# A change to a kernel

A Trainium2 kernel in raw Bass. Each change is traced through the code before it is run; then its result is given, and at the end why.

## The kernel

This version passes the check below. Parts that the changes do not touch are left out, as marked.

~~~python
from contextlib import ExitStack
import numpy as np
import concourse.bass as bass
from concourse import mybir
F32 = mybir.dt.float32
F32R = mybir.dt.float32r
BF16 = mybir.dt.bfloat16
ALU = mybir.AluOpType
ACT = mybir.ActivationFunctionType
AX_X = mybir.AxisListType.X
P = 128
ROUND = 12582912.0
WHOLE = 8388608.0
LN_EPS = 1e-5
# ... lines 15 to 21 stand in the diff
        self.sem, self.per = sem, per
        self.base = self.n = 0
        self.round = None
# ... lines 25 to 30 left out
    def link(self, eng, ins):
        self.n += 1
        ins.then_inc(self.sem, 1)
        done = self.n if self.round is None else self.round * self.per + (self.base + self.n)
        eng.wait_ge(self.sem, done)
def xattn_ffn_kernel(nc, A, x3_dram, out):
    B, T, D = A["x"].shape
    S = A["ctx"].shape[2]
    INNER = A["wq0"].shape[1]
    F = A["f0w1T"].shape[1]
    H = 16
    DH0 = INNER // H
    DH1 = D // H
    DC = D // P
    IC = INNER // P
    FC = F // P
    KT = 3
    SK = S // KT
    SE = S + S % 2
    HT = 4
    assert SK * KT == S and SK <= P and IC == 8 and FC == 8 and DC == 2 and HT * T <= 512
    CH = 4
    NCH = B // CH
    CW = CH * T
    assert NCH * CH == B and CW <= 512
# ... lines 56 to 62 stand in the diff
        def sem(name):
            return ctx.enter_context(nc.semaphore(name))
        ps = ctx.enter_context(nc.psum_tensor("ps", [P, 4, 512], F32))
        pt = ctx.enter_context(nc.psum_tensor("pt", [P, 2, 512], F32))
        pa = ctx.enter_context(nc.psum_tensor("pa", [P, 2, 512], F32))
        pt_b0, pt_b1 = (pt[:, n, :].bitcast(BF16) for n in range(2))
# ... lines 69 to 76 stand in the diff
        ropq = sb("ropq", [T, 2, DH1])
        ropk = sb("ropk", [SK, KT, 2, DH1])
        nwq = sb("nwq", [T, 2, DH1])
        nwk = sb("nwk", [SK, 2, DH1])
        with nc.sbuf_tensor("last_weights", [P, 2, DC * INNER], F32) as wqo0:
            pass
        wq0 = sb("wq0", [P, DC, INNER])
        wo0_hi = sb("wo0_hi", [P, IC, D], F32R)
        with nc.sbuf_tensor("w3", [P, 2, DC * F], F32) as w3_room:
            pass
        w3 = [w3_room[:, n, :] for n in range(2)]
        wk0 = [sb(f"wk0_{n}", [P, DC, INNER], F32R) for n in ("hi", "lo")]
        wv0 = [sb(f"wv0_{n}", [P, DC, INNER], F32R) for n in ("hi", "lo")]
        wkv1 = [sb(f"wkv1_{n}", [P, DC, 2 * D], F32R) for n in ("hi", "lo")]
# ... lines 91 to 102 left out
        with nc.sbuf_tensor("stage", [P, 2, 2048], F32) as stage_room:
            pass
        stage = [stage_room[:, n, :] for n in range(2)]
        oT_lo = sb("oT_lo", [P, IC, T], F32R)
        spare = sb("spare", [P, 2048 - IC * T])
        wo0_lo = sb("wo0_lo", [P, IC, D], F32R)
        xin = sb("xin", [T, D])
        xbo = sb("xbo", [T, D])
# ... lines 111 to 125 stand in the diff
        prob_rings = [prob_first[:, :, :], f1w_room[0:T, 0:4 * S].rearrange("p (h s) -> p h s", h=4)]
        def prob(p, n):
            return prob_rings[p % 4 // 2][:, 2 * (p % 2) + n, :]
        probT = sb("probT", [SK, 8, KT, T])
        def flat(t, dt=F32):
            names = "abcde"[: len(t.shape) - 1]
            v = t[:] if len(names) == 1 else t[:].rearrange(f"p {' '.join(names)} -> p ({' '.join(names)})")
            return v.bitcast(dt)
        with nc.sbuf_tensor("hq3_room", [P, IC * T], F32) as hq3_room:
# ... lines 135 to 145 left out
        st = sb("st", [T, 4, 8])
        am = sb("am", [T, 8])
# ... lines 148 to 165 stand in the diff
        mr = sb("mr", [T, B, 2])
        mx3 = sb("mx3", [T, B])
        t8 = sb("t8", [P, 16, FC])
        wnat = [flat(wqo0, BF16)[:, n * DC * F:(n + 1) * DC * F] for n in range(2)]
        xqT3 = flat(wqo0, BF16)[:, 0:NCH * DC * CW].rearrange("p (c d n) -> p c d n", c=NCH, d=DC)
        scaled = flat(prob_first)[:, 0:CH * D].rearrange("p (c d) -> p c d", c=CH)
# ... lines 172 to 183 left out
        dg2 = flat(z)[:, 2 * B:2 * B + 2 * D].rearrange("p (n d) -> p n d", n=2)
        names = (
            "const_in wk0_in wv0_in wkv1_in f0w1_in f0w2_in late_in w_hi w_lo ident_ready zeros_ready "
            "wsum_ready wsum_done w_quant wo0_in wo0_hi wo0_lo f1w1_in f1w2_in "
            "x_in ctx_in cT_hi cT_lo k0_ready k0_sb v0_ready v0_sb var0 rstd0 xn0_ready xT0_ready xT0_sb "
            "q0_ready q0_sb xbo_ready scores maxed exped recip normed pT pT_even pT_odd pv o_sb o_lo wo_ready x1_ready "
# ... lines 190 to 196 stand in the diff
        s = {n: sem(n) for n in names}
        block = ctx.enter_context(nc.Block())
# ... lines 199 to 217 left out
        def _(sp):
            def load_w(dst, src, name):
                sp.dma_start(dst, src).then_inc(s[name], 16)
            def load_ctx(k):
                sp.dma_start(craw[:], A["ctx"][k].rearrange("(c p) s -> p c s", p=P)).then_inc(s["ctx_in"], 16)
            def load_x(k):
                sp.dma_start(xin[:], A["x"][k]).then_inc(s["x_in"], 16)
            load_w(ident[:], A["ident"], "ident_ready")
            load_ctx(0)
# ... lines 227 to 233 stand in the diff
            load_w(wq0[:], A["wq0"].rearrange("(c p) n -> p c n", p=P), "const_in")
            sp.wait_ge(s["w_lo"], 1)
            load_w(stage[0][:, 0:DC * 2 * D], A["wkv1"].rearrange("(c p) n -> p c n", p=P), "wkv1_in")
            sp.wait_ge(s["w_lo"], 2)
# ... lines 238 to 242 left out
            sp.wait_ge(s["w_lo"], 3)
            load_w(stage[0], A["f0w2T"].rearrange("(c p) n -> p c n", p=P), "f0w2_in")
            sp.wait_ge(s["w_quant"], 1)
            load_w(stage[1], A["wo0"].rearrange("(c p) n -> p c n", p=P), "wo0_in")
            def next_inputs(k):
                sp.wait_ge(s["cT_lo"], k)
                load_ctx(k)
                sp.wait_ge(s["xn0_ready"], k)
                sp.wait_ge(s["xbo_ready"], k)
                load_x(k)
            def store_rows(b):
                sp.wait_ge(s["x3_ready"], b + 2)
                sp.dma_start(x3_dram[b], x3[:]).then_inc(s["x3_out"], 16)
# ... lines 256 to 259 left out
            sp.wait_ge(s["k0_ready"], B * IC)
# ... lines 261 to 264 left out
            def load_rows(first, end, name):
                sp.dma_start(x3_all[:, first:end, :], x3_rows[:, first:end, :]).then_inc(s[name], 16)
# ... lines 267 to 273 stand in the diff
            load_rows(B - CH, B, "x3_last")
            out_rows = out.rearrange("(c n) t d -> c t n d", n=CH)
            with sp.Fori(0, NCH) as c:
                for n in range(2):
                    sp.wait_ge(s["o3_sum"], c * 2 + (n + 3))
                    sp.dma_start(out_rows[c][:, 2 * n:2 * n + 2, :], outc[:, 2 * n:2 * n + 2, :])\
                        .then_inc(s[("o3_low", "o3_high")[n]], 16)
            sp.wait_ge(s["o3_low"], 16 * NCH + 16)
            sp.wait_ge(s["o3_high"], 16 * NCH + 16)
        @block.tensor
        def _(pe):
# ... lines 285 to 289 left out
            def k0_proj(k, pieces, loop):
                for j in pieces:
                    if j == 2 and loop:
                        pe.wait_ge(s["x3_ready"], k)
                    if j >= 4:
                        pe.wait_ge(s["k0_sb"], k * IC + (j - 3))
# ... lines 296 to 299 left out
            def v0_proj(k, pieces):
                for i in pieces:
                    if i < 3:
                        pe.wait_ge(s["k0_sb"], k * IC + (i + 5))
# ... lines 304 to 306 left out
            def v0_terms(i, first=0, end=len(TERMS)):
                t, half = i // 2, i % 2
                return exact3(v0_bank(i), lambda l, c: cT[l][:, c, t * SK:(t + 1) * SK],
                              lambda r, c: wv0[r][:, c, half * 512:(half + 1) * 512], first, end)
            def x0_transpose(k):
                pe.wait_ge(s["k0_sb"], k * IC + IC)
# ... lines 313 to 316 left out
            def q0_proj(k, g, heads=range(HT)):
                pe.wait_ge(s["v0_sb"], k * 6 + (g + 1))
                pe.wait_ge(s["xT0_sb"], k + 1)
                for j in heads:
                    for c in range(DC):
                        last = pe.matmul(ps[:, g + 1, j * T:(j + 1) * T],
                                         wq0[:, c, (HT * g + j) * P:(HT * g + j + 1) * P], xn0T[:, c, :], start=(c == 0), stop=(c == DC - 1))
                if HT - 1 in heads:
                    last.then_inc(s["q0_ready"], 1)
            def scores(i, part, b):
# ... lines 327 to 341 stand in the diff
                    pe.wait_ge(s["pT_even"], at(i, part, b))
                    pe.wait_ge(s["pT_odd"], at(i, part, b))
                    pe.wait_ge(s["normed"], 2 * at(i, part, b) + 2)
                    pe.matmul(pt[:, 0, 511:512], identb[0:64, :], identb[0:64, 0:1], start=True, stop=True)
                    for n in range(2):
                        for t in range(KT):
# ... lines 348 to 390 left out
            def wo1_product(b):
# ... lines 392 to 394 left out
                last.then_inc(s["wo1_ready"], 1)
            def wo0_product(b, half):
                pe.wait_ge(s["o_sb"], b * 3 + (half + 1))
                if half == 0:
                    pe.wait_ge(s["o_lo"], b * 2 + 1)
                for o, w in ((oT, wo0_lo), (oT, wo0_hi), (oT_lo, wo0_hi)):
                    if half == 1 and o is oT_lo:
                        pe.wait_ge(s["o_lo"], b * 2 + 2)
                    for j in range(HT * half, HT * half + HT):
                        last = pe.matmul(pa[0:T, 0, 0:D], o[:, j, :], w[:, j, :], start=(j == 0 and w is wo0_lo),
                                         stop=(j == IC - 1 and o is oT_lo))
                if half == 1:
# ... lines 407 to 419 stand in the diff
                        scores(i + AHEAD, part, b)
                    if part == MIDDLE and i == 0:
# ... lines 422 to 459 left out
            def rest(b, last_batch):
                values0(G - 1, MIDDLE, b - 1)
                if not last_batch:
                    pe.wait_ge(s["kv1_sb"], b * KT + KT)
# ... lines 464 to 468 left out
                if not last_batch:
                    k0_terms(0, 4).then_inc(s["k0_ready"], 1)
                    k0_proj(b + 1, range(1, 4), True)
                    pe.wait_ge(s["k0_sb"], b * IC + (IC + 1))
# ... lines 473 to 478 left out
                pe.matmul(pa[:, 1, 0:T], ones[0:T, :], diag[:], start=True, stop=True).then_inc(s["rb_ready"], 1)
# ... lines 480 to 488 left out
                if not last_batch:
                    k0_proj(b + 1, [5, 6, 7], True)
                    v0_proj(b + 1, [0, 1])
                    pe.wait_ge(s["k0_sb"], b * IC + (IC + 7))
# ... lines 493 to 504 left out
                for j in range(FC):
                    if j % HT == 0:
                        pe.wait_ge(s["hq_ready"], b * 2 + (j // HT + 1))
                    last = pe.transpose((pt_b0, pt_b1)[j // HT][:, (j % HT) * T:(j % HT + 1) * T],
                                        hq[:, j * P:(j + 1) * P], identb[0:T, 0:T])
# ... lines 510 to 520 stand in the diff
                    last = pe.matmul(pt[0:T, 0, 0:D], hqT[:, j, :], f0w2[:, j, :], start=(j == 0), stop=(j == FC - 1))
                last.then_inc(s["ffn_ready"], 1)
# ... lines 523 to 528 stand in the diff
                    last = pe.transpose(pt[:, 0, c * T:(c + 1) * T], xn[:, c * P:(c + 1) * P], ident[0:T, 0:T])
# ... lines 530 to 536 stand in the diff
                last.then_inc(s["q1_ready"], 1)
                if not last_batch:
                    v0_terms(4, 0, 2)
# ... lines 540 to 542 left out
                    v0_terms(4, 2).then_inc(s["v0_ready"], 1)
                else:
                    query_turn(b, 0)
# ... lines 546 to 551 stand in the diff
            def weight_sum(n):
                pe.wait_ge(s["wsum_ready"], n + 1)
                pe.matmul(pt[:, 0, n:n + 1], ones[:], wmean[:, n:n + 1], start=True, stop=True)\
# ... lines 555 to 558 left out
            k0_proj(0, range(IC), False)
            pe.wait_ge(s["w_lo"], 2)
            v0_proj(0, range(2))
            pe.wait_ge(s["zeros_ready"], 1)
# ... lines 563 to 569 stand in the diff
            v0_proj(0, [4, 5])
            weight_sum(1)
            pe.wait_ge(s["late_in"], 64)
            pe.wait_ge(s["w_quant"], 1)
            pe.wait_ge(s["w_lo"], 3)
            pe.wait_ge(s["k0_sb"], IC)
# ... lines 576 to 586 left out
            for n in range(2):
                pe.wait_ge(s["dve_end"], n + 2)
                if n == 1:
                    pe.wait_ge(s["x3_ready"], B + 1)
# ... lines 591 to 597 left out
            pe.transpose(pt[0:1, 0, 0:T], t8[0:T, 0, 0:1], ident[0:T, 0:T]).then_inc(s["g_ready"], 1)
# ... lines 599 to 626 left out
            pe.transpose(pt[0:1, 0, 0:P], t8[:, 2, 0:1], ident[:]).then_inc(s["g_ready"], 1)
# ... lines 628 to 661 left out
        def _(act):
            def copy(dst, src):
                return act.activation(dst, src, ACT.Copy)
            def ctx_hi(k):
                act.wait_ge(s["ctx_in"], k * 16 + 16)
                copy(cT[0][:, :, 0:S], craw[:]).then_inc(s["cT_hi"], 1)
            def k0_copy(k, pieces):
                for j in pieces:
                    act.wait_ge(s["k0_ready"], k * IC + (j + 1))
                    copy(kT0[:, j, 0:S], ps[:, (j + 1) % 4, 0:S]).then_inc(s["k0_sb"], 1)
            def x0_copy(k):
                act.wait_ge(s["xT0_ready"], k + 1)
                copy(xn0T[:], ps[:, 0, 0:DC * T].rearrange("p (c t) -> p c t", c=DC)).then_inc(s["xT0_sb"], 1)
# ... lines 675 to 689 left out
            def exps(i, part, b):
                layer, p = pair_of(i, part)
# ... lines 692 to 694 left out
                for n in range(2):
                    g = layer * H + 2 * p + n
                    ins = act.activation(prob(i, n), ps[0:T, 2 * (i % 2) + n, 0:S], ACT.Exp, bias=nmx[:, g:g + 1],
                                         accum_out=rsum[:, g:g + 1])
                ins.then_inc(s["exped"], 1)
            def kv1_copy(b, t):
                act.wait_ge(s["kv1_ready"], b * KT + (t + 1))
# ... lines 702 to 705 left out
            def attention(part, b):
                count = G if part == MIDDLE else PAIRS
                k = 0 if part == OPENING else b + 1
                for i in range(count):
                    if part == OPENING and i == 5:
                        act.wait_ge(s["wo0_in"], 16)
                        copy(wo0_hi[:], stage[1].rearrange("p (c n) -> p c n", c=IC)).then_inc(s["wo0_hi"], 1)
# ... lines 713 to 730 left out
                    kv1_copy(k, 2)
                else:
# ... lines 733 to 741 stand in the diff
            def rest(b, last_batch):
                if not last_batch:
                    ctx_hi(b + 1)
                act.wait_ge(s["pv"], at(G, MIDDLE, b - 1))
                copy(oT[:, HT:IC, :], pa[:, 1, 0:HT * T].rearrange("p (j t) -> p j t", j=HT)).then_inc(s["o_sb"], 1)
                if not last_batch:
                    k0_copy(b + 1, range(0, 4))
                act.wait_ge(s["xqT_ready"], b + 1)
                copy(xqT[:], pt_b0[:, 0:DC * T].rearrange("p (c t) -> p c t", c=DC)).then_inc(s["xqT_sb"], 1)
                act.wait_ge(s["rb_ready"], b + 1)
                copy(rb[:], pa[:, 1, 0:T]).then_inc(s["rb_sb"], 1)
                if not last_batch:
                    k0_copy(b + 1, [4])
                for j in range(FC):
                    if j % HT == 0:
                        act.wait_ge(s["h_sb"], b * 2 + (j // HT + 1))
                    act.activation(z[:, j, :], hp[:, j, 0:T], ACT.Identity, bias=convb[:, j:j + 1],
                                   scale=convw[:, j, 0:1]).then_inc(s["conv0"], 1)
                if not last_batch:
                    k0_copy(b + 1, [5, 6])
                for n in range(2):
                    act.wait_ge(s["conv_ready"], b * 2 + (n + 1))
                    act.activation(th[:, HT * n:HT * n + HT, :], z[:, HT * n:HT * n + HT, :], ACT.Tanh, scale=0.5)\
                        .then_inc(s["tanh_ready"], 1)
                    if n == 0 and not last_batch:
                        k0_copy(b + 1, [7])
# ... lines 768 to 773 stand in the diff
                    v0_copy(b + 1, [2])
                for n, bank in enumerate((pt_b0, pt_b1)):
# ... lines 776 to 784 stand in the diff
                copy(xn2T[:], pt[:, 0, 0:DC * T].rearrange("p (c t) -> p c t", c=DC)).then_inc(s["xn2T_sb"], 1)
                if not last_batch:
                    exps(0, MIDDLE, b)
                act.wait_ge(s["q1_read"], b + 1)
                act.activation(qsq, pa[0:T, 0, 0:D], ACT.Square, scale=st[:, 2, 2:3]).then_inc(s["q1_sq"], 1)
                if not last_batch:
# ... lines 791 to 796 left out
            for n, (dst, src, arrived) in enumerate(((wk0, stage[0], "wk0_in"), (wv0, stage[1], "wv0_in"))):
                act.wait_ge(s[arrived], 16)
                copy(flat(dst[0], F32R), src).then_inc(s["w_hi"], 1)
# ... lines 800 to 805 left out
            copy(flat(wkv1[0], F32R), stage[0][:, 0:DC * 2 * D]).then_inc(s["w_hi"], 1)
# ... lines 807 to 818 left out
            for n, w in enumerate((f1w1, f1w2)):
                for c in range(DC):
                    act.wait_ge(s["wT_ready"], 2 * n + c + 1)
                    src = ps[:, 2 * n + c, :].bitcast(BF16)
                    if n == 0:
                        copy(w[:, c, :], src).then_inc(s["wT_sb"], 1)
# ... lines 825 to 827 left out
            def centre(c):
                for n in range(CH):
                    row = x3_all[:, bass.ds(c * CH + n, 1), :].rearrange("p a d -> p (a d)")
                    act.activation(x3n[:, n, :], row, ACT.Relu,
                                   bias=row_scale[:, 1, bass.ds(c * CH + n, 1)],
                                   scale=row_scale[:, 0, bass.ds(c * CH + n, 1)]).then_inc(s["xn3_ready"], 1)
# ... lines 834 to 850 left out
            def relu(c, i):
# ... lines 852 to 855 left out
                for f in range(2):
                    n = 2 * i + f
                    act.activation(hrel[u % 4][:, f, :], hidden_b[u % 2][:, f, :], ACT.Relu,
                                   bias=t8[:, 5, n:n + 1], scale=t8[:, 4, n:n + 1]).then_inc(s["hB_relu"], 1)
# ... lines 860 to 862 left out
            copy(row2[:], pa[0:T, 0:2, 0:D]).then_inc(s["row_sb"], 1)
# ... lines 864 to 867 left out
        def _(dve):
            step = Steps(s["dve_steps"], DVE_STEPS)
            def link(ins):
                step.link(dve, ins)
            def q0_copy(k, g):
                dve.wait_ge(s["q0_ready"], k * 2 + (g + 1))
                dve.tensor_scalar(q0[:, HT * g:HT * g + HT, :],
                                  ps[:, g + 1, 0:HT * T].rearrange("p (j t) -> p j t", j=HT),
                                  DH0 ** -0.5, None, ALU.mult).then_inc(s["q0_sb"], 1)
# ... lines 877 to 898 left out
            def row_max(i, part, b):
                layer, p = pair_of(i, part)
# ... lines 901 to 905 left out
            def row_sum(i, part, b):
                layer, p = pair_of(i, part)
                g = layer * H + 2 * p
                dve.wait_ge(s["exped"], at(i + 1, part, b))
# ... lines 910 to 928 stand in the diff
                dve.tensor_tensor(oT_lo[:, part, :], pa[:, half, 0:HT * T].rearrange("p (j t) -> p j t", j=HT),
                                  oT[:, part, :].bitcast(F32), ALU.subtract).then_inc(s["o_lo"], 1)
            def k1_squares(b, t):
                dve.wait_ge(s["kv1_sb"], b * KT + (t + 1))
                dve.tensor_reduce(krs[:, 0, t * H:(t + 1) * H], k1a[:, t, :].rearrange("p (h e) -> p h e", e=DH1),
                                  AX_X, ALU.add).then_inc(s["k1_sq"], 1)
# ... lines 935 to 942 left out
            def ternary(n, part):
# ... lines 944 to 957 left out
                elif part == 4:
                    link(dve.tensor_scalar(w, w, ROUND, 1.0, ALU.subtract, ALU.min))
                    dve.tensor_scalar(flat((f0w1, f0w2)[n], BF16), w, -1.0, None, ALU.max).then_inc(s["w_quant"], 1)
            def x3_step(n, b):
                if n == 0:
                    dve.wait_ge(s["wo1_ready"], b + 1)
                    dve.wait_ge(s["x3_out"], b * 16 + 16)
                    dve.tensor_tensor(x3[:], ps[0:T, 3, 0:D], x2[:], ALU.add).then_inc(s["x3_ready"], 1)
                elif n == 1:
                    dve.wait_ge(s["x3_ready"], b + 2)
# ... lines 968 to 975 left out
            def attention(part, b):
# ... lines 977 to 993 left out
                if part == OPENING:
                    dve.wait_ge(s["wo0_hi"], 1)
                    dve.tensor_tensor(wo0_lo[:], stage[1].rearrange("p (c n) -> p c n", c=IC), wo0_hi[:].bitcast(F32),
                                      ALU.subtract).then_inc(s["wo0_lo"], 1)
# ... lines 998 to 1002 left out
                if part != CLOSING:
                    k1_squares(k, 2)
                    dve.wait_ge(s["k1_sq"], k * KT + KT)
                    dve.tensor_scalar(krs[:, 1, :], krs[:, 0, :], 1.0 / DH1, RMS_EPS, ALU.mult, ALU.add)\
                        .then_inc(s["k1_var"], 1)
# ... lines 1008 to 1010 left out
            def scales(n, part):
                w, rows, width = ((w3[0], FC, D), (w3[1], DC, F))[n]
# ... lines 1013 to 1022 left out
                else:
                    dve.tensor_scalar(wnat[n], w, ROUND, ROUND, ALU.add, ALU.subtract).then_inc(s["dve_end"], 1)
            def rest(b, last_batch):
# ... lines 1026 to 1036 left out
                dve.tensor_tensor(x1[:], pa[0:T, 0, 0:D], xbo[:], ALU.add).then_inc(s["x1_ready"], 1)
# ... lines 1038 to 1042 left out
                dve.tensor_scalar(diag[:], ident[0:T, 0:T], am[:, 2:3], None, ALU.mult).then_inc(s["diag_ready"], 1)
# ... lines 1044 to 1047 left out
                for n in range(2):
                    dve.wait_ge(s["h_ready"], b * 2 + (n + 1))
                    dve.tensor_tensor(hp[:, HT * n:HT * n + HT, 1:T + 1],
                                      pt[:, n, 0:HT * T].rearrange("p (j t) -> p j t", j=HT),
                                      rb[:].unsqueeze(1).to_broadcast([P, HT, T]), ALU.mult).then_inc(s["h_sb"], 1)
                dve.wait_ge(s["h_sb"], b * 2 + 2)
                for n in range(2):
                    for tap in (1, 2):
                        for j in range(HT * n, HT * n + HT):
                            if tap == 1:
                                dve.wait_ge(s["conv0"], b * FC + (j + 1))
                            ins = dve.scalar_tensor_tensor(z[:, j, :], hp[:, j, tap:tap + T], convw[:, j, tap:tap + 1],
# ... lines 1060 to 1062 left out
                        else:
                            ins.then_inc(s["conv_ready"], 1)
                for n in range(2):
                    dve.wait_ge(s["tanh_ready"], b * 2 + (n + 1))
                    half = slice(HT * n * T, (HT * n + HT) * T)
                    dve.scalar_tensor_tensor(flat(th)[:, half], flat(th)[:, half], 1.0, flat(z)[:, half], ALU.add,
                                             ALU.mult).then_inc(s["y_ready"], 1)
                for n, m in ((0, 3), (1, 6)):
                    dve.wait_ge(s["yT_ready"], b * 2 + (n + 1))
                    ins = dve.tensor_reduce(am[:, m:m + 1], pa[0:T, n, :], AX_X, ALU.max, apply_absolute_value=True)
                    if n == 0:
                        link(ins)
                        ins = dve.tensor_scalar(am[:, m:m + 1], am[:, m:m + 1], 2 * A8_EPS, None, ALU.max)
# ... lines 1076 to 1079 left out
                lo, hi = slice(0, F // 2), slice(F // 2, F)
                link(dve.tensor_scalar(hr[:, lo], pa[0:T, 0, :], am[:, 4:5], ROUND, ALU.mult, ALU.add))
                dve.tensor_scalar(hq[:, lo], hr[:, lo], ROUND, 127.0, ALU.subtract, ALU.min).then_inc(s["hq_ready"], 1)
                dve.wait_ge(s["hr_ready"], b + 1)
                dve.tensor_scalar(hq[:, hi], hr[:, hi], ROUND, ROUND, ALU.add, ALU.subtract).then_inc(s["hq_ready"], 1)
# ... lines 1085 to 1095 left out
                dve.tensor_scalar(xn[:], x2[:], st[:, 2, 0:1], None, ALU.subtract).then_inc(s["xn2_ready"], 1)
# ... lines 1097 to 1110 left out
                dve.tensor_tensor(xr[:].rearrange("p (h o e) -> p h o e", h=H, o=2), q[:, :, ::-1, :],
                                  sin.to_broadcast([T, H, 2, DH1 // 2]), ALU.mult).then_inc(s["q1_read"], 1)
# ... lines 1113 to 1129 left out
            dve.memset(x3[:], 0.0).then_inc(s["x3_out"], 16)
            dve.memset(xr[:], 0.0).then_inc(s["x3_ready"], 1)
# ... lines 1132 to 1142 left out
            dve.tensor_tensor(flat(wk0[1], F32R), stage[0], flat(wk0[0]), ALU.subtract).then_inc(s["w_lo"], 1)
            dve.wait_ge(s["w_hi"], 2)
            dve.tensor_tensor(flat(wv0[1], F32R), stage[1], flat(wv0[0]), ALU.subtract).then_inc(s["w_lo"], 1)
            dve.wait_ge(s["x_in"], 16)
            moments(xin[:], 0, 0)
# ... lines 1148 to 1154 stand in the diff
            dve.wait_ge(s["w_hi"], 3)
            dve.tensor_tensor(flat(wkv1[1], F32R), stage[0][:, 0:DC * 2 * D], flat(wkv1[0]), ALU.subtract)\
# ... lines 1157 to 1181 left out
            dve.tensor_scalar(mr[:, B - 1:B, 1], mr[:, B - 1:B, 1], LN_EPS, None, ALU.add).then_inc(s["dve_end"], 1)
# ... lines 1183 to 1220 left out
            def round_rows(c):
                dve.wait_ge(s["xn3_ready"], c * CH + CH)
                dve.tensor_scalar(xq3, x3n, ROUND, ROUND, ALU.add, ALU.subtract).then_inc(s["xq3_ready"], 1)
# ... lines 1224 to 1263 left out
            def scale_out(c, n):
# ... lines 1265 to 1267 left out
                dve.tensor_tensor(scaled[:, 2 * n:2 * n + 2, :], (pt, pa)[n][0:T, :, 0:D],
                                  row2[:, 0:1, :].to_broadcast([T, 2, D]), ALU.mult).then_inc(s["o3_scaled"], 1)
# ... lines 1270 to 1287 left out
        def _(pool):
            step = Steps(s["pool_steps"], POOL_STEPS)
# ... lines 1290 to 1297 left out
            def add_bias(k):
                pool.wait_ge(s["x_in"], k * 16 + 16)
                pool.tensor_tensor(xbo[:], xin[:], bo[:], ALU.add).then_inc(s["xbo_ready"], 1)
            def attention(part, b, first, end):
                for i in range(first, end):
                    layer, p = pair_of(i, part)
# ... lines 1304 to 1308 left out
            def rest(b, last_batch):
                step.begin(b)
                def heads(t, e=slice(None)):
                    return t.rearrange("p (h e) -> p h e", e=DH1)[:, :, e]
                lo, hi = slice(0, DH1 // 2), slice(DH1 // 2, DH1)
                for t in range(KT):
                    if t == KT - 1 and not last_batch:
                        ctx_lo(b + 1)
                    pool.wait_ge(s["k1_sq"], b * KT + (t + 1))
                    pool.tensor_tensor(heads(k1b[:, t, :]), heads(k1[:, t, :]),
                                       ropk[:, t, 0:1, :].to_broadcast([SK, H, DH1]), ALU.mult)
                    for e, o in ((lo, hi), (hi, lo)):
                        ins = pool.tensor_tensor(heads(k1a[:, t, :], e), heads(k1[:, t, :], o),
# ... lines 1322 to 1324 left out
                if not last_batch:
                    inverse_root(0, b + 1)
                inverse_root(1, b)
                pool.wait_ge(s["k1_var"], b + 1)
                step.link(pool, pool.tensor_tensor(krs[:, 2, :], krs[:, 1, :], nhalf[0:SK, :], ALU.pow))
# ... lines 1330 to 1344 stand in the diff
                    pool.tensor_tensor(qrs[:, 2, heads], qrs[:, 1, heads], nhalf[0:T, 0:8], ALU.pow)\
                        .then_inc(s["q1_rstd"], 1)
                if not last_batch:
# ... lines 1348 to 1350 left out
                query_root(1)
                attention(part, b, 0 if last_batch else 1, PAIRS if last_batch else G)
# ... lines 1353 to 1359 stand in the diff
                rest(b, False)
                step.end()
# ... lines 1362 to 1368 left out
            with pool.Fori(0, NCH) as c:
                for n in range(2):
                    half = slice(2 * n, 2 * n + 2)
                    pool.wait_ge(s["o3_sum"], c * 2 + (n + 1))
                    pool.tensor_tensor(x3n[:, half, :], x3_all[:, bass.ds(c * CH + 2 * n, 2), :],
                                       row2[:, 1:2, :].to_broadcast([T, 2, D]), ALU.add).then_inc(s["x3b_ready"], 1)
# ... lines 1375 to 1385 left out
def kernel(x, ctx_1024, L0_xattn_Wq, L0_xattn_Wk, L0_xattn_Wv, L0_xattn_Wo, L0_xattn_bo, L0_ffn_w1, L0_ffn_conv_w,
# ... lines 1387 to 1390 left out
    B, T, D = x.shape
    S = ctx_1024.shape[1]
    F = L0_ffn_w1.shape[0]
    H, KT = 16, 3
    DH0, DH1 = L0_xattn_Wq.shape[1] // H, D // H
    f = np.float32
    rows = np.arange(P)
# ... lines 1398 to 1404 left out
    ropk = _rope_table(1000.0, np.arange(S), DH1).reshape(KT, S // KT, 2, DH1).swapaxes(0, 1)
    arrays = {
# ... lines 1407 to 1409 left out
        "f0w1T": np.asarray(L0_ffn_w1).T, "f0w2T": np.asarray(L0_ffn_w2).T,
        "convw": columns(np.asarray(L0_ffn_conv_w)[:, 0, :]), "convb": columns(L0_ffn_conv_b),
        "wkv1": np.concatenate([np.asarray(L1_xattn_Wk).T, np.asarray(L1_xattn_Wv).T], 1),
        "wq1": np.asarray(L1_xattn_Wq).T, "wo1": np.asarray(L1_xattn_Wo).T,
        "nwq": norm_rows(L1_xattn_q_norm_w, T), "nwk": norm_rows(L1_xattn_k_norm_w, S // KT),
# ... lines 1415 to 1421 stand in the diff
    for name, a in arrays.items():
        a = np.ascontiguousarray(a)
# ... lines 1424 to 1430 left out
~~~

## The check

Each version is built for the chip and then run in the instruction-level simulator with its race detector on. The run must end, and the outputs must be finite and agree with the reference within bounds. A version can fail by a data race, a semaphore race, a deadlock, NaN or inf, wrong values, a read of memory that it has not written, or a refusal by the build. The simulator fills memory that was never written with NaN and refuses most reads of bytes that still belong to an earlier tile. The race detector takes semaphore waits and drains, with what follows from them, as order. Queue order serves between TensorE's matmuls and transposes, except in the row-tile case below; on another engine it does not order a compute instruction's write after an earlier compute instruction's read, whatever the distance. It also counts as data races, when nothing orders them, two engines on one PSUM bank and 32-partition quadrant, reads included; two matmuls from different row tiles of one tiling mode into one bank and quadrant; and two Pool instructions in which different Q7 cores both read or both write the same 16 partitions, the cores being counted from each operand's start partition. A wait on an engine's compute instruction covers its earlier compute instructions. Most reads of SBUF or PSUM bytes last written under another tensor's name are refused, padding included.

## Change 1, to the kernel above

~~~diff
--- before.py
+++ after.py
@@ -15,7 +15,7 @@
 RMS_EPS = 1e-6
 A8_EPS = 1e-5
 U8_EPS = 1e-8
-DVE_STEPS = 21
+DVE_STEPS = 25
 POOL_STEPS = 7
 class Steps:
     def __init__(self, sem, per):
@@ -56,7 +56,7 @@
     assert B * D <= IC * SE + KT * INNER + 3 * KT * D and NCH * DC * CW <= 4 * DC * INNER
     G = H
     PAIRS = H // 2
-    HEADS1 = [8 * c + n for c in range(DC) for n in (0, 4, 2, 6, 1, 5, 3, 7)]
+    HEADS1 = [8 * c + n for c in range(DC) for n in (0, 2, 4, 6, 1, 3, 5, 7)]
     with ExitStack() as ctx:
         def sb(name, shape, dt=F32):
             return ctx.enter_context(nc.sbuf_tensor(name, shape, dt))
@@ -69,8 +69,8 @@
         pa_b0 = pa[:, 0, :].bitcast(BF16)
         ident = sb("ident", [P, P])
         identb = sb("identb", [P, P], BF16)
+        identr = sb("identr", [P, P], F32R)
         ones = sb("ones", [P, P])
-        mask1 = sb("mask1", [P, 4])
         nhalf = sb("nhalf", [P, KT * H])
         lneps = sb("lneps", [P, 1])
         bo = sb("bo", [T, D])
@@ -111,15 +111,21 @@
         craw = sb("craw", [P, DC, S])
         cT = [sb(f"cT_{n}", [P, DC, SE], F32R) for n in ("hi", "lo")]
         k0_size, v0_size, k1_size = IC * SE, KT * INNER, KT * D
-        room = sb("room", [P, k0_size + v0_size + 3 * k1_size])
+        with nc.sbuf_tensor("room", [P, k0_size + v0_size + 3 * k1_size], F32) as room:
+            pass
+        kv0_room = sb("kv0_room", [P, k0_size + v0_size])
+        k1x = sb("k1x", [SK, KT, H, 2, DH1], F32R)
+        k1b_room = sb("k1b_room", [P, k1_size])
         kT0 = room[:, 0:k0_size].rearrange("p (c s) -> p c s", c=IC)
         v0 = room[:, k0_size:k0_size + v0_size].rearrange("p (k n) -> p k n", k=KT)
         k1, k1a, k1b = (room[0:SK, k0_size + v0_size + n * k1_size:k0_size + v0_size + (n + 1) * k1_size]
                         .rearrange("p (k d) -> p k d", k=KT) for n in range(3))
         x3_all = room[0:T, 0:B * D].rearrange("p (b d) -> p b d", b=B)
         EARLY = min((k0_size + v0_size) // D, B - CH - 1)
-        q0_room = sb("q0", [P, 2 * IC * T])
-        q0 = q0_room[:, 0:IC * T].rearrange("p (j t) -> p j t", j=IC)
+        with nc.sbuf_tensor("q0_room", [P, 2 * IC * T], F32) as q0_room:
+            pass
+        q0 = sb("q0", [P, IC, T])
+        qx = sb("qx", [P, 2, HT, T], F32R)
         xn0T = sb("xn0T", [P, DC, T])
         xn2T = sb("xn2T", [P, DC, T])
         prob_first = sb("prob", [T, 4, S])
@@ -148,18 +154,20 @@
         diag = sb("diag", [T, T])
         rb = sb("rb", [P, T])
         hp = sb("hp", [P, FC, T + 2])
-        z = sb("z", [P, FC, T])
-        th = sb("th", [P, FC, T])
-        hr = sb("hr", [T, F])
+        with nc.sbuf_tensor("z", [P, FC, T], F32) as z, nc.sbuf_tensor("th", [P, FC, T], F32) as th:
+            pass
+        kx = sb("kx", [P, HT, SE], F32R)
+        gate_back = sb("gate_back", [P, 2 * FC * T - HT * SE])
+        with nc.sbuf_tensor("hr", [T, F], F32) as hr:
+            pass
+        q1x = sb("q1x", [T, 2, H, 2, DH1], F32R)
         hq = sb("hq", [T, F], BF16)
         hqT = sb("hqT", [P, FC, T], BF16)
         krs = sb("krs", [SK, 3, KT * H])
-        qsq = hr[:, 0:D]
+        qsq = flat(hq, F32)[:, 0:D]
         q1b = sb("q1b", [T, D])
         qrs = sb("qrs", [T, 3, H])
-        kT1 = sb("kT1", [P, DC, S])
         v1 = sb("v1", [SK, KT, H // 2, 4, DH1])
-        q1 = q0_room[:, IC * T:IC * T + DC * 4 * T].rearrange("p (c m t) -> p c m t", c=DC, m=4)
         nmx = sb("nmx", [T, 2 * H])
         rsum = sb("rsum", [T, 2 * H])
         rinv = sb("rinv", [T, 2 * H])
@@ -190,7 +198,7 @@
             "var1 rstd1 xq_ready diag_ready xqT_ready rb_ready xqT_sb rb_sb kv1_ready kv1_sb h_ready h_sb conv0 "
             "conv_ready tanh_ready y_ready yT_ready am_ready hr_ready hq_ready hqT_ready hqT_sb ffn_ready x2_ready "
             "var2 rstd2 xn2_ready xn2T_ready xn2T_sb q1_ready q1_sq q1_var q1_rstd q1_read q1_rope q1_norm q1T_ready q1_sb q1_sb_act "
-            "k1_sq k1_var k1_rope k1T_ready k1T_sb wo1_ready x3_ready x3_out dve_steps pool_steps "
+            "k1_sq k1_var k1_norm k1_hi k1_pad k1_rope k1T_ready k1T_sb wo1_ready x3_ready x3_out dve_steps pool_steps "
             "dve_end wT_ready wT_sb rstd3 g_ready g_used x3_in x3_last scales3 xn3_ready xq3_ready xq3T_ready xq3T_sb hA_ready "
             "hA_max row_ready row_sb hB_ready hB_relu hB_q o3_ready o3_scaled x3b_ready o3_sum o3_low o3_high"
         ).split()
@@ -227,7 +235,7 @@
             load_x(0)
             load_w(stage[0], A["wk0"].rearrange("(c p) n -> p c n", p=P), "wk0_in")
             load_w(stage[1], A["wv0"].rearrange("(c p) n -> p c n", p=P), "wv0_in")
-            small = [(mask1, "mask1"), (bo, "bo"), (ropq, "ropq"), (ropk, "ropk"), (nwq, "nwq"),
+            small = [(bo, "bo"), (ropq, "ropq"), (ropk, "ropk"), (nwq, "nwq"),
                      (nwk, "nwk"), (convw, "convw"), (convb, "convb")]
             for dst, name in small:
                 load_w(dst[:], A[name], "const_in")
@@ -267,7 +275,7 @@
             sp.wait_ge(s["x3_out"], 16 * (B - 1) + 16)
             sp.wait_ge(s["pv"], at(0, CLOSING, B - 1))
             load_rows(0, EARLY, "x3_in")
-            sp.wait_ge(s["k1T_ready"], B * DC)
+            sp.wait_ge(s["k1T_ready"], B * HT)
             load_rows(EARLY, B - CH, "x3_in")
             store_rows(B - 1)
             sp.wait_ge(s["x3_out"], 16 * B + 16)
@@ -327,15 +335,18 @@
                 layer, p = pair_of(i, part)
                 if part != OPENING or i >= 2:
                     pe.wait_ge(s["exped"], at(i - 1, part, b))
-                for n in range(2):
-                    if layer == 0:
+                if layer == 0:
+                    for n in range(2):
                         r = DH0 * n
-                        q, k = q0[r:r + DH0, p, :], kT0[r:r + DH0, p, 0:S]
-                    else:
-                        h = HEADS1[2 * p + n]
-                        r = 64 * (h % 8 // 4)
-                        q, k = q1[r:r + 64, h // 8, h % 4, :], kT1[r:r + 64, h // 8, :]
-                    last = pe.matmul(ps[0:T, 2 * (i % 2) + n, 0:S], q, k, start=True, stop=True)
+                        last = pe.matmul(ps[0:T, 2 * (i % 2) + n, 0:S], q0[r:r + DH0, p, :], kT0[r:r + DH0, p, 0:S],
+                                         start=True, stop=True)
+                else:
+                    for x in range(2):
+                        for n in range(2):
+                            h = HEADS1[2 * p + n]
+                            r = 32 * (h % 4)
+                            last = pe.matmul(ps[0:T, 2 * (i % 2) + n, 0:SE], qx[r:r + 32, x, h // 4, :],
+                                             kx[r:r + 32, h // 4, :], start=(x == 0), stop=(x == 1))
                 last.then_inc(s["scores"], 1)
             def turn(i, part, b):
                 if by_rows(i, part):
@@ -407,13 +418,27 @@
                     last.then_inc(s["wo_ready"], 1)
             def query_turn(b, c):
                 pe.wait_ge(s["q1_norm"], b * DC + (c + 1))
-                pe.transpose(pa[:, 1, c * T:(c + 1) * T], q1b[:, c * P:(c + 1) * P], ident[0:T, 0:T])\
-                    .then_inc(s["q1T_ready"], 1)
+                if c == 1:
+                    pe.wait_ge(s["q1_sb"], b + 1)
+                for x in range(2):
+                    for g in range(2):
+                        heads = q1x[:, x, 8 * c + 4 * g:8 * c + 4 * g + 4, :, :].rearrange("p h y e -> p (h y e)")
+                        last = pe.matmul(pa[:, 1, (2 * x + g) * T:(2 * x + g + 1) * T], heads, identr[0:T, 0:T],
+                                         start=True, stop=True)
+                last.then_inc(s["q1T_ready"], 1)
+            def keys_turn(b, tiles):
+                for g in tiles:
+                    for t in range(KT):
+                        last = pe.matmul(pa[:, g % 2, t * (SK + 1):(t + 1) * (SK + 1)],
+                                         k1x[:, t, 4 * g:4 * g + 4, :, :].rearrange("p h x e -> p (h x e)"),
+                                         identr[0:SK, 0:SK + 1], start=True, stop=True)
+                    last.then_inc(s["k1T_ready"], 1)
             def attention(part, b):
                 count = G if part == MIDDLE else PAIRS
                 for i in range(count):
                     if part == MIDDLE and pair_of(i + AHEAD, part) == (1, 0):
                         pe.wait_ge(s["q1_sb"], b + 1)
+                        pe.wait_ge(s["k1_pad"], b + 1)
                     if part != OPENING and pair_of(i + AHEAD, part) == (1, HT):
                         pe.wait_ge(s["q1_sb_act"], b + 1)
                     if i + AHEAD < count:
@@ -510,11 +535,7 @@
                     if j % HT == HT - 1:
                         last.then_inc(s["hqT_ready"], 1)
                 pe.wait_ge(s["k1_rope"], b + 1)
-                for c in range(DC):
-                    for t in range(KT):
-                        last = pe.transpose(pa[:, c, t * SK:(t + 1) * SK], k1b[:, t, c * P:(c + 1) * P],
-                                            ident[0:SK, 0:SK])
-                    last.then_inc(s["k1T_ready"], 1)
+                keys_turn(b, range(2))
                 for j in range(FC):
                     if j % HT == 0:
                         pe.wait_ge(s["hqT_sb"], b * 2 + (j // HT + 1))
@@ -523,6 +544,9 @@
                 if not last_batch:
                     pe.wait_ge(s["q0_sb"], b * 2 + 3)
                     scores(0, MIDDLE, b)
+                pe.wait_ge(s["k1T_sb"], b * HT + 2)
+                keys_turn(b, range(2, HT))
+                if not last_batch:
                     v0_proj(b + 1, [3])
                 pe.wait_ge(s["xn2_ready"], b + 1)
                 for c in range(DC):
@@ -530,7 +554,7 @@
                 last.then_inc(s["xn2T_ready"], 1)
                 if not last_batch:
                     q0_proj(b + 1, 1, range(1, HT))
-                pe.wait_ge(s["k1T_sb"], b * DC + DC)
+                pe.wait_ge(s["k1T_sb"], b * HT + HT)
                 pe.wait_ge(s["xn2T_sb"], b + 1)
                 for c in range(DC):
                     last = pe.matmul(pa[0:T, 0, 0:D], xn2T[:, c, :], wq1[:, c, :], start=(c == 0), stop=(c == DC - 1))
@@ -546,6 +570,7 @@
                     pe.wait_ge(s["q1_sb"], b + 1)
                     query_turn(b, 1)
                     pe.wait_ge(s["x3_ready"], b + 1)
+                    pe.wait_ge(s["k1_pad"], b + 1)
                     pe.wait_ge(s["q1_sb"], b + 1)
                     for i in range(AHEAD):
                         scores(i, CLOSING, b)
@@ -563,7 +588,7 @@
             weight_sum(0)
             x0_transpose(0)
             v0_proj(0, [2])
-            pe.wait_ge(s["const_in"], 144)
+            pe.wait_ge(s["const_in"], 128)
             q0_proj(0, 0)
             v0_proj(0, [3])
             q0_proj(0, 1)
@@ -733,9 +758,8 @@
                     o1_copy(part, b)
             def query_copies(b):
                 act.wait_ge(s["q1T_ready"], b * DC + DC)
-                for m in range(4):
-                    ins = act.activation(q1[:, 1, m, :], pa[:, 1, T:2 * T], ACT.Copy, scale=mask1[:, m:m + 1])
-                ins.then_inc(s["q1_sb_act"], 1)
+                copy(qx[:, :, 2:4, :], pa[:, 1, 0:4 * T].rearrange("p (x g t) -> p x g t", x=2, g=2))\
+                    .then_inc(s["q1_sb_act"], 1)
             def o1_copy(part, b):
                 act.wait_ge(s["pv"], at(PAIRS + (LEAD if part == MIDDLE else 0), part, b))
                 copy(oT1[:], pa[:, 1, 0:DC * T].rearrange("p (j t) -> p j t", j=DC)).then_inc(s["o_sb"], 1)
@@ -768,6 +792,8 @@
                 if not last_batch:
                     v0_copy(b + 1, [0, 1])
                     x0_copy(b + 1)
+                act.wait_ge(s["k1_norm"], b + 1)
+                copy(k1x[:, :, :, 0, :], k1b.rearrange("p k (h e) -> p k h e", e=DH1)).then_inc(s["k1_hi"], 1)
                 act.wait_ge(s["am_ready"], b + 1)
                 act.activation(hr[:, F // 2:F], pa[0:T, 1, :], ACT.Copy, scale=am[:, 4:5]).then_inc(s["hr_ready"], 1)
                 if not last_batch:
@@ -776,9 +802,10 @@
                     act.wait_ge(s["hqT_ready"], b * 2 + (n + 1))
                     copy(hqT[:, HT * n:HT * n + HT, :], bank[:, 0:HT * T].rearrange("p (c t) -> p c t", c=HT))\
                         .then_inc(s["hqT_sb"], 1)
-                for c in range(DC):
-                    act.wait_ge(s["k1T_ready"], b * DC + (c + 1))
-                    copy(kT1[:, c, :], pa[:, c, 0:S]).then_inc(s["k1T_sb"], 1)
+                for g in range(HT):
+                    act.wait_ge(s["k1T_ready"], b * HT + (g + 1))
+                    copy(kx[:, g, 0:S].rearrange("p (k s) -> p k s", k=KT),
+                         pa[:, g % 2, 0:KT * (SK + 1)].rearrange("p (k s) -> p k s", k=KT)[:, :, 0:SK]).then_inc(s["k1T_sb"], 1)
                 if not last_batch:
                     v0_copy(b + 1, [3])
                 act.wait_ge(s["xn2T_ready"], b + 1)
@@ -910,19 +937,23 @@
                 dve.reciprocal(rinv[:, g:g + 2], rsum[:, g:g + 2]).then_inc(s["recip"], 1)
             def query_masks(b):
                 dve.wait_ge(s["q1T_ready"], b * DC + 1)
-                dve.tensor_tensor(q1[:, 0, :, :], pa[:, 1, 0:T].unsqueeze(1).to_broadcast([P, 4, T]),
-                                  mask1[:].unsqueeze(2).to_broadcast([P, 4, T]), ALU.mult).then_inc(s["q1_sb"], 1)
+                dve.tensor_copy(qx[:, :, 0:2, :], pa[:, 1, 0:4 * T].rearrange("p (x g t) -> p x g t", x=2, g=2))\
+                    .then_inc(s["q1_sb"], 1)
             def query_squares(b):
                 dve.wait_ge(s["q1_sq"], b + 1)
                 link(dve.tensor_reduce(qrs[:, 0, :], qsq.rearrange("p (h e) -> p h e", e=DH1), AX_X, ALU.add))
-                dve.tensor_scalar(qrs[:, 1, :], qrs[:, 0, :], 1.0 / DH1, RMS_EPS, ALU.mult, ALU.add)\
+                dve.tensor_scalar(qrs[:, 1, :], qrs[:, 0, :], 1.0, DH1 * RMS_EPS, ALU.mult, ALU.add)\
                     .then_inc(s["q1_var"], 1)
             def query_scale(b, c):
                 dve.wait_ge(s["q1_rope"], b + 1)
                 dve.wait_ge(s["q1_rstd"], b * DC + (c + 1))
                 half = q1b[:, c * P:(c + 1) * P].rearrange("p (h e) -> p h e", e=DH1)
-                dve.tensor_tensor(half, half, qrs[:, 2, 8 * c:8 * c + 8].unsqueeze(2).to_broadcast([T, 8, DH1]),
-                                  ALU.mult).then_inc(s["q1_norm"], 1)
+                hi, lo = (q1x[:, x, 8 * c:8 * c + 8, :, :] for x in range(2))
+                twice = half.unsqueeze(2).to_broadcast([T, 8, 2, DH1])
+                link(dve.tensor_tensor(half, half, qrs[:, 2, 8 * c:8 * c + 8].unsqueeze(2).to_broadcast([T, 8, DH1]),
+                                       ALU.mult))
+                link(dve.tensor_copy(hi, twice))
+                dve.tensor_tensor(lo, twice, hi.bitcast(F32), ALU.subtract).then_inc(s["q1_norm"], 1)
             def values_lo(b, half):
                 dve.wait_ge(s["o_sb"], b * 3 + (half + 1))
                 part = slice(HT * half, HT * half + HT)
@@ -1148,7 +1179,8 @@
             normalise(xn0[:], xin[:], 0, 0).then_inc(s["xn0_ready"], 1)
             dve.wait_ge(s["ident_ready"], 16)
             link(dve.tensor_copy(identb[:], ident[:]))
-            dve.wait_ge(s["const_in"], 144)
+            link(dve.tensor_copy(identr[:], ident[:]))
+            dve.wait_ge(s["const_in"], 128)
             for rope, w in ((ropq[:].unsqueeze(1), nwq), (ropk[:], nwk)):
                 n, k = rope.shape[0], rope.shape[1]
                 link(dve.tensor_tensor(rope, rope, w[:].unsqueeze(1).to_broadcast([n, k, 2, DH1]), ALU.mult))
@@ -1330,15 +1362,20 @@
                 pool.wait_ge(s["y_ready"], b * 2 + 2)
                 keys = k1b.rearrange("p k (h e) -> p (k h) e", e=DH1)
                 pool.tensor_tensor(keys, keys, krs[:, 2, :].unsqueeze(2).to_broadcast([SK, KT * H, DH1]), ALU.mult)\
-                    .then_inc(s["k1_rope"], 1)
+                    .then_inc(s["k1_norm"], 1)
                 if not last_batch:
                     pool.wait_ge(s["x1_ready"], b + 1)
                     add_bias(b + 1)
+                pool.wait_ge(s["k1_hi"], b + 1)
+                by_head = k1x.rearrange("p k h x e -> p (k h) x e")
+                pool.tensor_tensor(by_head[:, :, 1, :], keys, by_head[:, :, 0, :].bitcast(F32), ALU.subtract)\
+                    .then_inc(s["k1_rope"], 1)
                 if last_batch:
                     pool.wait_ge(s["dve_end"], 1)
                     pool.tensor_tensor(mr[:, 0:B - 1, 1], mr[:, 0:B - 1, 1], nhalf[0:T, 0:B - 1], ALU.pow)\
                         .then_inc(s["rstd3"], 1)
                 inverse_root(2, b)
+                pool.memset(kx[:, :, S:SE].bitcast(F32), 0.0).then_inc(s["k1_pad"], 1)
                 part = CLOSING if last_batch else MIDDLE
                 def query_root(c):
                     heads = slice(8 * c, 8 * c + 8)
@@ -1353,7 +1390,7 @@
             pool.wait_ge(s["zeros_ready"], 1)
             ctx_lo(0)
             inverse_root(0, 0)
-            pool.wait_ge(s["const_in"], 144)
+            pool.wait_ge(s["const_in"], 128)
             add_bias(0)
             attention(OPENING, 0, 0, PAIRS)
             with pool.Fori(0, B - 1) as b:
@@ -1415,7 +1452,6 @@
         "f1w1": L1_ffn_w1, "f1w2": L1_ffn_w2, "f1b1": columns(L1_ffn_b1), "f1b2": columns(L1_ffn_b2),
         "ropq": _rope_table(32.0, np.arange(T), DH1), "ropk": ropk,
         "ident": np.eye(P, dtype=f),
-        "mask1": ((rows[:, None] // DH1 % 4 == np.arange(4)) * f(DH1 ** -0.5)).astype(f),
     }
     nc = bacc.Bacc("TRN2", target_bir_lowering=False, num_devices=1)
     feed, aps = {}, {}
~~~

### Trace

**Step 1, the hunks in order.**
- `DVE_STEPS` 21→25.
- `HEADS1` reordered.
- `identr` is added, `mask1` dropped.
- `room` is allocated and released, with `kv0_room`, `k1x`, `k1b_room` in its bytes. `q0_room` gets the same treatment, with `q0` and `qx` in its place.
- `z`/`th` are shared with `kx` and `gate_back`, `hr` with `q1x`. `qsq` moves to `hq`. `kT1` and `q1` are gone.
- Semaphores `k1_norm`, `k1_hi`, `k1_pad` are new.
- `const_in` counts 144→128; `k1T_ready`/`k1T_sb` count HT per batch.
- Layer 1 scores become two matmuls per head on 32 rows. `query_turn` and `keys_turn` are F32R identity products into `pa`.
- ACT: `query_copies`, `k1_hi`, `kx` copies. DVE: `query_masks`, variance scale, `query_scale`, `identr`. Pool: `k1_norm`, low part, pad memset.

**Step 2, arithmetic of the scores.** DH1 = 256/16 = 16, so four heads × 2 × 16 = 128 columns per group. `q1x[:, x]` holds (hi,hi) for x=0 and (lo,lo) for x=1; `k1x` holds (hi,lo). The 32-row products give qhi·(khi+klo), then qlo·(khi+klo), which is the whole product. Head h sits in group h//4 at rows 32·(h%4). `query_turn(b, c)` places groups 2c and 2c+1 at `(2*x+g)*T`, and both copies read them as "(x g t)" into `qx[:, :, 0:2]` and `qx[:, :, 2:4]`. The factor DH1^-0.5, formerly in `mask1`, appears from `1.0, DH1 * RMS_EPS`: (16·(mean+eps))^-0.5. The values agree.

**Step 3, row tiles.** Pair 0 is heads 0 and 2: rows 0 and 64. Pair 2 is heads 1 and 3: rows 32 and 96. Does one bank receive two row tiles unordered? The bank is `2 * (i % 2) + n`, so the two heads differ in bank, and x=0 and x=1 of one head share a row tile. Two pairs later the bank is reused, behind `pe.wait_ge(s["exped"], at(i - 1, part, b))`, and exps waited on `maxed`, which DVE's `row_max` gives after `scores`. Pairs 0 to 3 are heads 0..7, hence c=0, which fits the existing `q1_sb_act` wait at pair HT.

**Step 4, `k1x` over `k1` and `k1a`.** `kv0_room` has k0+v0 columns; `k1x` has 2·KT·D, exactly `k1` plus `k1a`. `k1b` lies beyond it and is still read through `room`. ACT overwrites `k1`/`k1a` after `act.wait_ge(s["k1_norm"], b + 1)`. Pool signalled that after its rope reads, and after `k1_sq`, which covers the DVE read of the squares. Pool writes the low half after `k1_hi`, which implies its own `k1_norm` multiply is finished, so `keys` is not stale. PE waits `k1_rope`. Both halves on all SK rows are written under `k1x` before that read. The next `kv1_copy` waits on a later PE product. SP loads the late rows only after `k1T_ready` reaches B·HT, the last reading group.

**Step 5, `kx` over `z` and `th`.** Could a copy or the memset hit bytes still being read? The ACT copy of group 0 waits `k1T_ready`. PE issued that group after the `hq` transposes, which wait on `hq_ready` and therefore on `yT_ready`. PE's reads of `th` and DVE's reads of `z` are finished by then. The Pool memset of column S stands after `inverse_root(2, b)`; its body is left out, but it makes the root of var2, which derives from `x2`, itself after `ffn_ready`. ACT writes 0:S and the memset S:SE, disjoint. PE waits `k1_pad` before the first layer 1 scores in MIDDLE and CLOSING. The next `z` write by ACT follows the exps of every pair, hence all `kx` reads. The tail's uses of `z`, such as `dg2`, are written on lines left out; their order after the last scores cannot be read.

**Step 6, `pa` banks.** `keys_turn(b, range(2))` uses banks 0 and 1 after `hq_ready`, whose second increment itself waited on `hr_ready`, so both readers of `pa` are done. Groups 2 and 3 wait `k1T_sb` b·4+2: trip 0 gives 2, trip 1 gives 6. ACT copies group 0 at count 1 and group 3 at count 4. The q1 product waits b·4+4. Width is KT·(SK+1), at most 387 columns, inside a bank. The spare column multiplies zeros of `identr` and is not copied. `query_turn(b,1)` reuses the same columns; the new `q1_sb` wait holds it behind the DVE read. ACT's `query_copies` comes after turn 1 as before.

**Step 7, cycles.** ACT now waits `k1_norm` before `am_ready`. Pool's path to it needs `cT_hi`, `k1_sq`, var0, rstd1's input, `k1_var` and `y_ready`. ACT has already given tanh, and `x0_copy(b+1)` needed xn0 too, so nothing there depends on later ACT work. `k1_rope` precedes `inverse_root(2)`, and of these two ffn needs only `k1_rope`. ACT's wait for group 2 needs PE to pass `q0_sb` and ffn; DVE supplies `q0_sb` from a product issued earlier. No cycle appears in the printed lines. If the MIDDLE call of `query_turn(b,1)` came before DVE's copy the new wait would still be met, since `query_masks` needs only turn 0.

**Step 8, `q1x` and `qsq`.** `q1x` is T × 2·16·2·16 = 1024 floats, equal to `hr` with F = 1024. DVE fills it after its last read of `hr`, with `link` waits between. `qsq` in `hq` takes 256 of 512 float columns; PE's transposes of `hq` precede `ffn_ready`, and ACT writes after `q1_read`. The next `hq` write follows the linked reduce. `query_scale` adds two links, called twice per batch: 21+4 = 25.

**Step 9, counts and legality.** `small` has seven loads plus `wq0`: 8·16 = 128. Every printed wait is changed. `identr` is linked long before PE needs it. Engine patterns have at most three free dimensions. Odd SK makes SK+1 even. Space falls, since `kT1` goes and only 512 bytes arrive. Some things stay open. `gate_back` needs 16T > 4·SE, with sizes not printed. `k1x.rearrange` is called on a tensor rather than on `k1x[:]`, as other lines do it. The Trainium skill does not say whether 32-row F32R tiles have a further restriction.

**Step 10, weighing.** No printed line yields a fault. The riskiest access is the pad and copy into `kx` over `z`/`th`, closed by the `k1T_ready` chain and `pe.wait_ge(s["k1_pad"], b + 1)`. A build refusal over the aliasing or the operand form is the main residue, then an unseen tail write into `z`. The forecast is that the version passes.

Verdict before the run: it passes the check (chance of passing: 75 in 100).

### Result

The version passed the check. It also gave the right result on a Trainium2 chip.

## Why change 1 passed

A near version read memory that it had not written, or went out of bounds:

~~~text
RuntimeError: Attempt to read data for sbuf tensor kx (id: 75) accessed memory that's potentially conflicting with
  - z (line 157, 
~~~

From that version to this one:

~~~diff
--- before.py
+++ after.py
@@ -199,5 +199,5 @@
             "conv_ready tanh_ready y_ready yT_ready am_ready hr_ready hq_ready hqT_ready hqT_sb ffn_ready x2_ready "
             "var2 rstd2 xn2_ready xn2T_ready xn2T_sb q1_ready q1_sq q1_var q1_rstd q1_read q1_rope q1_norm q1T_ready q1_sb q1_sb_act "
-            "k1_sq k1_var k1_norm k1_hi k1_rope k1T_ready k1T_sb wo1_ready x3_ready x3_out dve_steps pool_steps "
+            "k1_sq k1_var k1_norm k1_hi k1_pad k1_rope k1T_ready k1T_sb wo1_ready x3_ready x3_out dve_steps pool_steps "
             "dve_end wT_ready wT_sb rstd3 g_ready g_used x3_in x3_last scales3 xn3_ready xq3_ready xq3T_ready xq3T_sb hA_ready "
             "hA_max row_ready row_sb hB_ready hB_relu hB_q o3_ready o3_scaled x3b_ready o3_sum o3_low o3_high"
@@ -439,4 +439,5 @@
                     if part == MIDDLE and pair_of(i + AHEAD, part) == (1, 0):
                         pe.wait_ge(s["q1_sb"], b + 1)
+                        pe.wait_ge(s["k1_pad"], b + 1)
                     if part != OPENING and pair_of(i + AHEAD, part) == (1, HT):
                         pe.wait_ge(s["q1_sb_act"], b + 1)
@@ -570,4 +571,5 @@
                     query_turn(b, 1)
                     pe.wait_ge(s["x3_ready"], b + 1)
+                    pe.wait_ge(s["k1_pad"], b + 1)
                     pe.wait_ge(s["q1_sb"], b + 1)
                     for i in range(AHEAD):
@@ -1374,4 +1376,5 @@
                         .then_inc(s["rstd3"], 1)
                 inverse_root(2, b)
+                pool.memset(kx[:, :, S:SE].bitcast(F32), 0.0).then_inc(s["k1_pad"], 1)
                 part = CLOSING if last_batch else MIDDLE
                 def query_root(c):
~~~

The easiest place to break is the odd last column of `kx`. Layer 1 scores read `kx[r:r + 32, h // 4, :]`, all SE columns. The ACT copy fills only `kx[:, g, 0:S]`, and SE is S + S % 2.

When S is odd, column S holds whatever `z` and `th` left there, because `kx` takes their bytes.

The near version lacked the memset. Its message names a read of `kx` conflicting with `z`, which fits that column. The rule is the check's own: most reads of bytes last written under another tensor's name are refused, padding included.

Here `pool.memset(kx[:, :, S:SE].bitcast(F32), 0.0)` writes the column under the right name. It must stand inside `rest`, since ACT and DVE write `z` again in every batch.

The memset is on Pool and the reader is TensorE, so an order is needed too. `pe.wait_ge(s["k1_pad"], b + 1)` supplies it before the first layer 1 scores, once in `attention` for MIDDLE and once on the last-batch path. The wait states that order directly. Without it a longer chain would still lead from the memset to the scores: Pool's later `query_root` gives `q1_rstd`, DVE's `query_scale` waits for it and gives `q1_norm`, and PE's `query_turn` leads to `q1_sb`. The form with only the memset was not run.

The memset must also follow the last use of `z` and `th`. In Pool's own code `pool.wait_ge(s["y_ready"], b * 2 + 2)` covers DVE's `z` reads and `th` writes. PE's `th` reads rest on `inverse_root(2, b)`, whose body is left out.

The trace in hindsight. The forecast was right. Step 5 decided it: ACT writes 0:S, the memset S:SE, and PE waits `k1_pad` on both the MIDDLE and CLOSING paths; step 10 ranked this access riskiest. It stopped short of saying that the full-width read makes the memset necessary. Step 5 leans on the unprinted body of `inverse_root`, and step 8 infers that `query_scale` is called twice per batch from left-out lines; 21 + 4 = 25 agrees. The pass settles for the check the open doubts on the size of `gate_back`, the form `k1x.rearrange`, 32-row F32R tiles and the tail's use of `z`. The chip run gave the right result too.

To carry over. When a buffer is laid over another tensor's bytes and read at a padded width, check that the pad columns are written under the new name after each reuse, and that the reading engine waits for that write on every path.
